# Group norm, self-attention with output projection, and residual over eight images

A Trainium2 kernel in raw Bass, and a series of changes to it. Each change is traced through the code, then its result is given.

Each of the eight images is normalised per group, projected to queries, keys and values, passed through attention of 1024 pixels by 1024 pixels, projected again and added to the residual. Queries and keys are split into a high and a low part, and a row of -1.0 in `keys_guard` against a row of maxima in `queries_lo` subtracts each query's maximum inside the score matmuls. The tensor engine writes PSUM (`scores`, `wide`, `attn`, `misc`); scalar takes exponentials and copies, vector does statistics, splits, maxima and the final scaling, gpsimd sums the probabilities, and sync moves data. Every engine runs a prologue, image 0, a `Fori` loop over images 1 to 4, and three peeled images, preparing image b + 1 or b + 2 while image b is attended. Nothing is scheduled automatically: counting semaphores such as `fills_done`, `coef_made` and `inv_done` order every hand-over, and buffers named with `u` alternate by image parity.

## The reference

~~~python
import numpy as np
import jax
import jax.numpy as jnp
def _softmax(x, axis=-1):
    return jax.nn.softmax(x, axis=axis)
def _gelu(x):
    return jax.nn.gelu(x, approximate=True)
def _silu(x):
    return jax.nn.silu(x)
def _sigmoid(x):
    return jax.nn.sigmoid(x)
def _layernorm(x, axis=-1, eps=1e-05):
    m = jnp.mean(x, axis=axis, keepdims=True)
    v = jnp.var(x, axis=axis, keepdims=True)
    return (x - m) / jnp.sqrt(v + eps)
def _scatter_add(tgt, idx, src, axis=0):
    return tgt.at[idx].add(src)
def _segment_sum(src, seg, n):
    return jax.ops.segment_sum(src, seg, n)
kernel_name = 'mk_conv_seq_d1_conv_nhwc128_r2_e515cf'
def setup_inputs(seed: int=0):
    np.random.seed(seed)
    _w = jnp.asarray
    def _rec_inputs():
        import jax
        import jax.numpy as jnp
        _gk = jax.random.key(seed)
        x = -0.0002928 + 1 * jax.random.normal(jax.random.fold_in(_gk, 1), (8, 32, 32, 64), jnp.float32)
        return x
    x = _rec_inputs()
    def _L0_conv_setup():
        import jax, jax.numpy as jnp
        import numpy as np
        GROUPS = 8
        EPS = 1e-05
        def group_norm(x, gamma, beta):
            B, H, W, C = x.shape
            g = GROUPS
            xg = x.reshape(B, H, W, g, C // g)
            mean = jnp.mean(xg, axis=(1, 2, 4), keepdims=True)
            var = jnp.var(xg, axis=(1, 2, 4), keepdims=True)
            xg = (xg - mean) / jnp.sqrt(var + EPS)
            return gamma * xg.reshape(B, H, W, C) + beta
        key = jax.random.key(seed)
        ks = jax.random.split(key, 6)
        B, H, W, C = (8, 32, 32, 64)
        s = 1.0 / np.sqrt(C)
        return {'x': jax.random.normal(ks[0], (B, H, W, C), jnp.float32), 'gamma': jnp.ones((C,), jnp.float32), 'beta': jnp.zeros((C,), jnp.float32), 'wq': jax.random.normal(ks[1], (C, C), jnp.float32) * s, 'bq': jnp.zeros((C,), jnp.float32), 'wk': jax.random.normal(ks[2], (C, C), jnp.float32) * s, 'bk': jnp.zeros((C,), jnp.float32), 'wv': jax.random.normal(ks[3], (C, C), jnp.float32) * s, 'bv': jnp.zeros((C,), jnp.float32), 'wp': jax.random.normal(ks[4], (C, C), jnp.float32) * s, 'bp': jnp.zeros((C,), jnp.float32)}
    _L0_conv_all = _L0_conv_setup()
    _L0_conv_in = {k: v for k, v in _L0_conv_all.items() if k in ('gamma', 'beta', 'wq', 'bq', 'wk', 'bk', 'wv', 'bv', 'wp', 'bp')}
    del _L0_conv_all
    return {'x': x, 'L0_conv_gamma': _L0_conv_in['gamma'], 'L0_conv_beta': _L0_conv_in['beta'], 'L0_conv_wq': _L0_conv_in['wq'], 'L0_conv_bq': _L0_conv_in['bq'], 'L0_conv_wk': _L0_conv_in['wk'], 'L0_conv_bk': _L0_conv_in['bk'], 'L0_conv_wv': _L0_conv_in['wv'], 'L0_conv_bv': _L0_conv_in['bv'], 'L0_conv_wp': _L0_conv_in['wp'], 'L0_conv_bp': _L0_conv_in['bp']}
def reference(x, L0_conv_gamma, L0_conv_beta, L0_conv_wq, L0_conv_bq, L0_conv_wk, L0_conv_bk, L0_conv_wv, L0_conv_bv, L0_conv_wp, L0_conv_bp):
    import jax
    import jax.numpy as jnp
    def _L0_conv_ref(x, gamma, beta, wq, bq, wk, bk, wv, bv, wp, bp):
        import jax, jax.numpy as jnp
        import numpy as np
        GROUPS = 8
        EPS = 1e-05
        def group_norm(x, gamma, beta):
            B, H, W, C = x.shape
            g = GROUPS
            xg = x.reshape(B, H, W, g, C // g)
            mean = jnp.mean(xg, axis=(1, 2, 4), keepdims=True)
            var = jnp.var(xg, axis=(1, 2, 4), keepdims=True)
            xg = (xg - mean) / jnp.sqrt(var + EPS)
            return gamma * xg.reshape(B, H, W, C) + beta
        B, H, W, C = x.shape
        scale = jnp.asarray(C, jnp.float32) ** (-0.5)
        xn = group_norm(x, gamma, beta)
        N = H * W
        xf = xn.reshape(B, N, C)
        q = xf @ wq + bq
        k = xf @ wk + bk
        v = xf @ wv + bv
        attn = jnp.einsum('bnc,bmc->bnm', q, k) * scale
        attn = jax.nn.softmax(attn, axis=-1)
        out = jnp.einsum('bnm,bmc->bnc', attn, v)
        out = out @ wp + bp
        return (xf + out).reshape(B, H, W, C)
    def _gn(v, G=32, eps=1e-05):
        B_, H_, W_, C_ = v.shape
        g = v.reshape(B_, H_, W_, G, C_ // G)
        m = jnp.mean(g, axis=(1, 2, 4), keepdims=True)
        s = jnp.var(g, axis=(1, 2, 4), keepdims=True)
        return ((g - m) / jnp.sqrt(s + eps)).reshape(v.shape)
    def _ln_c(v, eps=1e-06):
        m = jnp.mean(v, axis=-1, keepdims=True)
        s = jnp.var(v, axis=-1, keepdims=True)
        return (v - m) / jnp.sqrt(s + eps)
    def _ln_t(v, eps=1e-05):
        m = jnp.mean(v, axis=-1, keepdims=True)
        s = jnp.var(v, axis=-1, keepdims=True)
        return (v - m) / jnp.sqrt(s + eps)
    def _to_tokens(v):
        B_, H_, W_, C_ = v.shape
        return v.reshape(B_, H_ * W_, C_)
    def _from_tokens(t, like):
        return t.reshape(like.shape)
    x = _L0_conv_ref(x, L0_conv_gamma, L0_conv_beta, L0_conv_wq, L0_conv_bq, L0_conv_wk, L0_conv_bk, L0_conv_wv, L0_conv_bv, L0_conv_wp, L0_conv_bp)
    return x
_drawn_inputs = setup_inputs
def setup_inputs(seed=0):
    import zlib
    import numpy as np
    out = dict(_drawn_inputs(seed))
    spreads = {'L0_conv_gamma': (1.0, 0.2),
     'L0_conv_beta': (0.0, 0.1),
     'L0_conv_bq': (0.0, 0.562),
     'L0_conv_bk': (0.0, 0.8),
     'L0_conv_bv': (0.0, 0.1),
     'L0_conv_bp': (0.0, 0.1)}
    factors = {}
    for name, (base, spread) in spreads.items():
        noise = np.random.default_rng([zlib.crc32(name.encode()), seed]).standard_normal(out[name].shape)
        drawn = base * np.exp(spread * noise) if base else spread * noise
        out[name] = jnp.asarray(drawn.astype(out[name].dtype))
    for name, factor in factors.items():
        out[name] = (out[name] * factor).astype(out[name].dtype)
    return out
~~~

## The kernel

This version passes the check below.

~~~python
import numpy as np
import concourse.bass as bass
from concourse import mybir
from contextlib import ExitStack
def attention_block(nc, x, gamma, beta, wq, bq, wk, bk, wv, bv, wp, bp, identity_in, group_mean_in, out):
    fp32 = mybir.dt.float32
    fp32r = mybir.dt.float32r
    ALU = mybir.AluOpType
    ACT = mybir.ActivationFunctionType
    AX = mybir.AxisListType
    BATCH, HEIGHT, WIDTH, C = x.shape
    PIXELS = HEIGHT * WIDTH
    P = 128
    T = PIXELS // P
    HALF = PIXELS // 2
    PAIRS = T // 2
    SCALE = float(C) ** -0.5
    EPS = 1e-5
    E_RING = 4
    DMA = 16
    FILLS = 10
    MOVES = 6
    x_nat = x.rearrange("b h w c -> b (h w) c").rearrange("b (p t) c -> b p (t c)", p=P)
    out_nat = out.rearrange("b h w c -> b (h w) c").rearrange("b (p t) c -> b p (t c)", p=P)
    def column(v):
        return v.rearrange("(c o) -> c o", o=1)
    def row(v):
        return v.rearrange("(o c) -> o c", o=1)
    ctx = ExitStack()
    with ctx:
        def sb(name, shape, dt=fp32):
            return ctx.enter_context(nc.sbuf_tensor(name, shape, dt))
        def ps(name, shape):
            return ctx.enter_context(nc.psum_tensor(name, shape, fp32))
        def sem(name):
            return ctx.enter_context(nc.semaphore(name))
        identity = sb("identity", [P, P])
        group_mean = sb("group_mean", [P, P])
        ones = sb("ones", [P, P])
        w_qk = sb("w_qk", [P, P])
        w_v2 = sb("w_v2", [P, P])
        w_p2 = sb("w_p2", [P, P])
        gamma_col = sb("gamma_col", [P, 1])
        beta_col = sb("beta_col", [C, 1])
        beta_wide = sb("beta_wide", [C, P])
        bias_qk_in = sb("bias_qk_in", [P, 1])
        bias_qk = sb("bias_qk", [P, 1])
        row_bv = sb("row_bv", [1, C])
        row_bp = sb("row_bp", [1, C])
        row_beta = sb("row_beta", [1, C])
        bias_v = sb("bias_v", [P, C])
        bias_out = sb("bias_out", [P, C])
        x_in = [sb(f"x_in{u}", [P, T * C]) for u in range(2)]
        x_T = sb("x_T", [P, HALF])
        xn_T = sb("xn_T", [P, HALF])
        bn6 = sb("bn6", [P, 6])
        part_means = bn6[:, 1:6:3]
        part_moments = bn6[:, 2:6:3]
        group_mean_of = sb("group_mean_of", [P, 1])
        mean_diff = sb("mean_diff", [P, 2])
        var_terms = sb("var_terms", [P, 4])
        var_eps = sb("var_eps", [P, 1])
        minus_half = sb("minus_half", [P, 1])
        rstd = sb("rstd", [P, 1])
        gain = sb("gain", [P, 1])
        diag = sb("diag", [C, 2, C])
        residual = sb("residual", [P, BATCH * T * C])
        centred = sb("centred", [P, T * C])
        scaled = sb("scaled", [P, T * C])
        hi = sb("hi", [P, PIXELS], fp32r)
        lo = sb("lo", [P, PIXELS], fp32r)
        queries_hi = [sb(f"queries_hi{u}", [P, PIXELS], fp32r) for u in range(2)]
        queries_lo = [sb(f"queries_lo{u}", [P, PIXELS], fp32r) for u in range(2)]
        keys_hilo = [sb(f"keys_hilo{u}", [P, PIXELS], fp32r) for u in range(2)]
        keys_guard = [sb(f"keys_guard{u}", [P, PIXELS], fp32r) for u in range(2)]
        values = [sb(f"values{u}", [P, T * C]) for u in range(2)]
        chunk_max = sb("chunk_max", [P, T])
        max_T = sb("max_T", [T, P], fp32r)
        probs = [sb(f"probs{k}", [P, PIXELS]) for k in range(E_RING)]
        prob_sum = [sb(f"prob_sum{u}", [P, PIXELS]) for u in range(2)]
        attn_T = sb("attn_T", [P, HALF])
        inv_den = sb("inv_den", [P, T])
        y_mul = sb("y_mul", [P, T * C])
        y_out = [sb(f"y_out{u}", [P, T * C]) for u in range(2)]
        scores = ps("scores", [P, PIXELS])
        wide = [ps(f"wide{k}", [P, PIXELS]) for k in range(2)]
        attn = ps("attn", [P, HALF])
        misc = ps("misc", [P, HALF])
        weights_in = sem("weights_in")
        x_loaded = [sem(f"x_loaded{u}") for u in range(2)]
        stacks_moved = sem("stacks_moved")
        max_placed = sem("max_placed")
        y_stored = [sem(f"y_stored{u}") for u in range(2)]
        fills_done = sem("fills_done")
        beta_wide_done = sem("beta_wide_done")
        biases_made = sem("biases_made")
        biases_done = sem("biases_done")
        xT_made = sem("xT_made")
        xT_copied = sem("xT_copied")
        bn_done = sem("bn_done")
        moments_done = sem("moments_done")
        mean_made = sem("mean_made")
        mean_done = sem("mean_done")
        diff_done = sem("diff_done")
        diff2_done = sem("diff2_done")
        var_made = sem("var_made")
        var_done = sem("var_done")
        rstd_done = sem("rstd_done")
        gain_done = sem("gain_done")
        xnT_done = sem("xnT_done")
        diag_done = sem("diag_done")
        coef_made = sem("coef_made")
        centred_done = sem("centred_done")
        scaled_done = sem("scaled_done")
        residual_done = sem("residual_done")
        qk_made = sem("qk_made")
        hi_done = sem("hi_done")
        lo_done = sem("lo_done")
        v_made = sem("v_made")
        values_done = sem("values_done")
        wide_made = sem("wide_made")
        max_done = sem("max_done")
        maxT_made = sem("maxT_made")
        maxT_done = sem("maxT_done")
        scores_made = sem("scores_made")
        exp_done = sem("exp_done")
        pv_done = sem("pv_done")
        sum_done = sem("sum_done")
        attnT_done = sem("attnT_done")
        y_made = sem("y_made")
        den_made = sem("den_made")
        inv_done = sem("inv_done")
        y_mul_done = sem("y_mul_done")
        y_done = sem("y_done")
        def per_channel(ap):
            return ap.unsqueeze(1).to_broadcast([P, T, C])
        def pixels(ap):
            return ap.rearrange("p (t c) -> p t c", t=T)
        FIRST, LOOP_FROM, LOOP_TO = 0, 1, BATCH - 3
        def all_images(eng, prologue, image):
            prologue()
            image(FIRST, FIRST % 2, prior=False, nxt=True, after=True)
            with eng.Fori(LOOP_FROM, LOOP_TO, 2) as b:
                image(b, LOOP_FROM % 2, prior=True, nxt=True, after=True)
                image(b + 1, (LOOP_FROM + 1) % 2, prior=True, nxt=True, after=True)
            image(BATCH - 3, (BATCH - 3) % 2, prior=True, nxt=True, after=True)
            image(BATCH - 2, (BATCH - 2) % 2, prior=True, nxt=True, after=False)
            image(BATCH - 1, (BATCH - 1) % 2, prior=True, nxt=False, after=False)
        block = ctx.enter_context(nc.Block())
        @block.sync
        def _(sp):
            def load_x(b, u):
                sp.dma_start(x_in[u][:, :], x_nat[bass.ds(b, 1)].rearrange("o p f -> (o p) f")).then_inc(x_loaded[u], DMA)
            def stack(p, u):
                sp.wait_ge(hi_done, 2 * p + 2)
                sp.dma_start(queries_hi[u][0:C, :].bitcast(fp32), hi[0:C, :].bitcast(fp32)).then_inc(stacks_moved, DMA)
                sp.dma_start(queries_hi[u][C:P, :].bitcast(fp32), hi[0:C, :].bitcast(fp32)).then_inc(stacks_moved, DMA)
                sp.dma_start(keys_hilo[u][0:C, :].bitcast(fp32), hi[C:P, :].bitcast(fp32)).then_inc(stacks_moved, DMA)
                sp.wait_ge(lo_done, 2 * p + 2)
                sp.dma_start(keys_hilo[u][C:P, :].bitcast(fp32), lo[C:P, :].bitcast(fp32)).then_inc(stacks_moved, DMA)
                sp.dma_start(keys_guard[u][0:C, :].bitcast(fp32), hi[C:P, :].bitcast(fp32)).then_inc(stacks_moved, DMA)
                sp.dma_start(queries_lo[u][0:C, :].bitcast(fp32), lo[0:C, :].bitcast(fp32)).then_inc(stacks_moved, DMA)
            def place_max(p, u):
                sp.wait_ge(maxT_done, p + 1)
                sp.dma_start(queries_lo[u][C:C + 1, :].bitcast(fp32).rearrange("o (t q) -> o t q", t=T),
                             max_T[:, :].bitcast(fp32)).then_inc(max_placed, DMA)
            def store(b, u):
                sp.wait_ge(y_done, b + 1)
                sp.dma_start(out_nat[bass.ds(b, 1)].rearrange("o p f -> (o p) f"), y_out[u][:, :]).then_inc(y_stored[u], DMA)
            def prologue():
                load_x(0, 0)
                sp.dma_start(identity[:, :], identity_in).then_inc(weights_in, DMA)
                sp.dma_start(group_mean[:, :], group_mean_in).then_inc(weights_in, DMA)
                load_x(1, 1)
                sp.wait_ge(fills_done, FILLS)
                stack(0, 0)
                place_max(0, 0)
            def image(b, u, prior, nxt, after):
                if after:
                    sp.wait_ge(centred_done, b + 1)
                    load_x(b + 2, u)
                if nxt:
                    stack(b + 1, 1 - u)
                if prior:
                    store(b - 1, 1 - u)
                if nxt:
                    place_max(b + 1, 1 - u)
            all_images(sp, prologue, image)
            store(BATCH - 1, (BATCH - 1) % 2)
            for u in range(2):
                sp.wait_ge(y_stored[u], DMA * (BATCH // 2))
        @block.gpsimd
        def _(pool):
            def rstd_of(s):
                pool.wait_ge(var_done, s + 1)
                if not isinstance(s, int) or s > 0:
                    pool.wait_ge(gain_done, s)
                nc.gpsimd.tensor_tensor(rstd[:, :], var_eps[:, :], minus_half[:, :], ALU.pow).then_inc(rstd_done, 1)
            def prologue():
                pool.wait_ge(fills_done, FILLS)
                rstd_of(0)
                rstd_of(1)
            def image(b, u, prior, nxt, after):
                for i in range(1, T):
                    pool.wait_ge(exp_done, 2 * T * b + 2 * i + 2)
                    if i == 1:
                        if not (isinstance(b, int) and b < 2):
                            pool.wait_ge(den_made, b - 1)
                        first = probs[0]
                    else:
                        pool.wait_ge(sum_done, (T - 1) * b + i - 1)
                        first = prob_sum[u]
                    nc.gpsimd.tensor_tensor(prob_sum[u][:, :], first[:, :], probs[i % E_RING][:, :],
                                            ALU.add).then_inc(sum_done, 1)
                    if i == 5 and after:
                        rstd_of(b + 2)
            all_images(pool, prologue, image)
        @block.scalar
        def _(act):
            def copy_xT(s):
                act.wait_ge(xT_made, s + 1)
                if not isinstance(s, int) or s > 0:
                    act.wait_ge(xnT_done, s)
                nc.scalar.copy(x_T[:, :], misc[:, :]).then_inc(xT_copied, 1)
            def split_hi(p):
                for h in range(2):
                    act.wait_ge(qk_made, 2 * p + h + 1)
                    if h == 0 and (not isinstance(p, int) or p > 0):
                        act.wait_ge(stacks_moved, MOVES * DMA * p)
                    nc.scalar.activation(hi[:, h * HALF:(h + 1) * HALF], wide[0][:, h * HALF:(h + 1) * HALF],
                                         ACT.Identity, bias=bias_qk[:, 0:1]).then_inc(hi_done, 1)
            def copy_attn(b):
                act.wait_ge(pv_done, T * b + T)
                if not isinstance(b, int) or b > 0:
                    act.wait_ge(y_made, b)
                nc.scalar.copy(attn_T[:, :], attn[:, :]).then_inc(attnT_done, 1)
            def prologue():
                act.dma_start(w_qk[0:C, 0:C], wq).then_inc(weights_in, DMA)
                act.dma_start(w_qk[0:C, C:P], wk).then_inc(weights_in, DMA)
                act.dma_start(w_qk[C:P, 0:C], wq).then_inc(weights_in, DMA)
                act.dma_start(w_qk[C:P, C:P], wk).then_inc(weights_in, DMA)
                act.dma_start(beta_col[:, :], column(beta)).then_inc(weights_in, DMA)
                act.dma_start(gamma_col[0:C, :], column(gamma)).then_inc(weights_in, DMA)
                act.dma_start(gamma_col[C:P, :], column(gamma)).then_inc(weights_in, DMA)
                act.dma_start(bias_qk_in[0:C, :], column(bq)).then_inc(weights_in, DMA)
                act.dma_start(bias_qk_in[C:P, :], column(bk)).then_inc(weights_in, DMA)
                act.wait_ge(fills_done, FILLS)
                act.dma_start(w_v2[0:C, 0:C], wv).then_inc(weights_in, DMA)
                act.dma_start(w_v2[C:P, C:P], wv).then_inc(weights_in, DMA)
                act.dma_start(w_p2[0:C, 0:C], wp).then_inc(weights_in, DMA)
                act.dma_start(w_p2[C:P, C:P], wp).then_inc(weights_in, DMA)
                act.dma_start(row_bv[:, :], row(bv)).then_inc(weights_in, DMA)
                act.dma_start(row_bp[:, :], row(bp)).then_inc(weights_in, DMA)
                act.dma_start(row_beta[:, :], row(beta)).then_inc(weights_in, DMA)
                copy_xT(0)
                act.wait_ge(biases_done, 3)
                split_hi(0)
                copy_xT(1)
            def image(b, u, prior, nxt, after):
                for i in range(T):
                    for h in range(2):
                        act.wait_ge(scores_made, 2 * T * b + 2 * i + h + 1)
                        if i >= E_RING:
                            act.wait_ge(pv_done, T * b + i - E_RING + 1)
                            act.wait_ge(sum_done, (T - 1) * b + max(i - E_RING, 1))
                        elif prior:
                            act.wait_ge(pv_done, T * b + i - E_RING + 1)
                            act.wait_ge(sum_done, (T - 1) * b + i - E_RING + 1)
                        nc.scalar.activation(probs[i % E_RING][:, h * HALF:(h + 1) * HALF],
                                             scores[:, h * HALF:(h + 1) * HALF], ACT.Exp,
                                             scale=SCALE).then_inc(exp_done, 1)
                    if i == 0:
                        if nxt:
                            split_hi(b + 1)
                        if prior:
                            copy_attn(b - 1)
                    if i == 2 and after:
                        copy_xT(b + 2)
            all_images(act, prologue, image)
            copy_attn(BATCH - 1)
        @block.vector
        def _(dve):
            def has_prior(b):
                return not isinstance(b, int) or b > 0
            def part_statistics(s):
                dve.wait_ge(xT_copied, s + 1)
                if has_prior(s):
                    dve.wait_ge(var_made, s)
                nc.vector.bn_stats(bn6[:, :], x_T[:, :]).then_inc(bn_done, 1)
                dve.wait_ge(bn_done, s + 1)
                nc.vector.tensor_scalar(var_terms[:, 2:4], part_moments, 2.0 / HALF, EPS, ALU.mult,
                                        ALU.add).then_inc(moments_done, 1)
            def mean_differences(s):
                dve.wait_ge(mean_made, s + 1)
                nc.vector.reduce_sum(group_mean_of[:, :], misc[:, 0:2], AX.X).then_inc(mean_done, 1)
                dve.wait_ge(mean_done, s + 1)
                nc.vector.tensor_scalar(mean_diff[:, :], part_means, group_mean_of[:, 0:1], None,
                                        ALU.subtract).then_inc(diff_done, 1)
                dve.wait_ge(diff_done, s + 1)
                nc.vector.tensor_tensor(var_terms[:, 0:2], mean_diff[:, :], mean_diff[:, :],
                                        ALU.mult).then_inc(diff2_done, 1)
            def variance(s):
                dve.wait_ge(var_made, s + 1)
                nc.vector.reduce_sum(var_eps[:, :], misc[:, 0:4], AX.X).then_inc(var_done, 1)
            def normalise(s, u):
                dve.wait_ge(rstd_done, s + 1)
                nc.vector.tensor_tensor(gain[:, :], rstd[:, :], gamma_col[:, :], ALU.mult).then_inc(gain_done, 1)
                dve.wait_ge(gain_done, s + 1)
                if has_prior(s):
                    dve.wait_ge(coef_made, s)
                nc.vector.tensor_scalar(diag[:, 0, :], identity[0:C, 0:C], gain[0:C, 0:1], None, ALU.mult)
                nc.vector.tensor_scalar(diag[:, 1, :], identity[0:C, 0:C], group_mean_of[0:C, 0:1], None,
                                        ALU.mult).then_inc(diag_done, 1)
                if has_prior(s):
                    dve.wait_ge(v_made, s)
                nc.vector.tensor_scalar(xn_T[:, :], x_T[:, :], group_mean_of[:, 0:1], gain[:, 0:1],
                                        ALU.subtract, ALU.mult).then_inc(xnT_done, 1)
            def residual_of(s, u):
                dve.wait_ge(coef_made, s + 1)
                nc.vector.tensor_tensor(pixels(centred[:, :]), pixels(x_in[u][:, :]), per_channel(misc[:, C:2 * C]),
                                        ALU.subtract).then_inc(centred_done, 1)
                dve.wait_ge(centred_done, s + 1)
                nc.vector.tensor_tensor(pixels(scaled[:, :]), pixels(centred[:, :]), per_channel(misc[:, 0:C]),
                                        ALU.mult).then_inc(scaled_done, 1)
                dve.wait_ge(scaled_done, s + 1)
                nc.vector.tensor_tensor(pixels(residual[:, bass.ds(s * (T * C), T * C)]), pixels(scaled[:, :]),
                                        per_channel(bias_out[:, :]), ALU.add).then_inc(residual_done, 1)
            def split_lo(p):
                for h in range(2):
                    half = slice(h * HALF, (h + 1) * HALF)
                    dve.wait_ge(hi_done, 2 * p + h + 1)
                    if h == 0 and has_prior(p):
                        dve.wait_ge(stacks_moved, MOVES * DMA * p)
                    nc.vector.scalar_tensor_tensor(lo[:, half], wide[0][:, half], bias_qk[:, 0:1],
                                                   hi[:, half].bitcast(fp32), ALU.add,
                                                   ALU.subtract).then_inc(lo_done, 1)
            def make_values(p, u):
                dve.wait_ge(v_made, p + 1)
                if not (isinstance(p, int) and p < 2):
                    dve.wait_ge(pv_done, T * (p - 1))
                nc.vector.tensor_tensor(pixels(values[u][:, :]), pixels(misc[:, :]), per_channel(bias_v[:, :]),
                                        ALU.add).then_inc(values_done, 1)
            def reduce_chunk(p, j):
                dve.wait_ge(wide_made, T * p + j + 1)
                if j == 0 and has_prior(p):
                    dve.wait_ge(maxT_made, p)
                nc.vector.reduce_max(chunk_max[:, j:j + 1], wide[j % 2][:, :], AX.X).then_inc(max_done, 1)
            def copy_maxT(p):
                dve.wait_ge(maxT_made, p + 1)
                if has_prior(p):
                    dve.wait_ge(max_placed, DMA * p)
                nc.vector.tensor_copy(max_T[:, :], misc[0:T, 0:P]).then_inc(maxT_done, 1)
            def finish(b, u):
                dve.wait_ge(den_made, b + 1)
                nc.vector.reciprocal(inv_den[:, :], wide[1][:, 0:T]).then_inc(inv_done, 1)
                dve.wait_ge(inv_done, b + 1)
                dve.wait_ge(y_made, b + 1)
                nc.vector.tensor_tensor(pixels(y_mul[:, :]), pixels(misc[:, :]),
                                        inv_den[:, :].unsqueeze(2).to_broadcast([P, T, C]),
                                        ALU.mult).then_inc(y_mul_done, 1)
                dve.wait_ge(y_mul_done, b + 1)
                if not (isinstance(b, int) and b < 2):
                    dve.wait_ge(y_stored[u], (b - u) * (DMA // 2))
                nc.vector.tensor_tensor(y_out[u][:, :], y_mul[:, :], residual[:, bass.ds(b * (T * C), T * C)],
                                        ALU.add).then_inc(y_done, 1)
            def prologue():
                nc.vector.memset(ones[:, :], 1.0).then_inc(fills_done, 1)
                nc.vector.memset(minus_half[:, :], -0.5).then_inc(fills_done, 1)
                nc.vector.memset(w_v2[:, :], 0.0).then_inc(fills_done, 1)
                nc.vector.memset(w_p2[:, :], 0.0).then_inc(fills_done, 1)
                for u in range(2):
                    nc.vector.memset(queries_lo[u][C:P, :].bitcast(fp32), 0.0).then_inc(fills_done, 1)
                    nc.vector.memset(keys_guard[u][C:P, :].bitcast(fp32), 0.0).then_inc(fills_done, 1)
                dve.wait_ge(fills_done, 8)
                nc.vector.memset(keys_guard[0][C:C + 1, :].bitcast(fp32), -1.0).then_inc(fills_done, 1)
                nc.vector.memset(keys_guard[1][C:C + 1, :].bitcast(fp32), -1.0).then_inc(fills_done, 1)
                part_statistics(0)
                dve.wait_ge(weights_in, DMA * 18)
                nc.vector.tensor_copy(beta_wide[:, :], beta_col[:, 0:1].to_broadcast([C, P])).then_inc(beta_wide_done, 1)
                mean_differences(0)
                variance(0)
                normalise(0, 0)
                dve.wait_ge(biases_made, 1)
                nc.vector.tensor_tensor(bias_qk[:, :], attn[:, 0:1], bias_qk_in[:, :], ALU.add).then_inc(biases_done, 1)
                nc.vector.tensor_copy(bias_v[:, :], attn[:, C:2 * C]).then_inc(biases_done, 1)
                nc.vector.tensor_copy(bias_out[:, :], attn[:, 2 * C:3 * C]).then_inc(biases_done, 1)
                dve.wait_ge(biases_done, 3)
                residual_of(0, 0)
                split_lo(0)
                make_values(0, 0)
                part_statistics(1)
                mean_differences(1)
                variance(1)
                normalise(1, 1)
                residual_of(1, 1)
                for j in range(T):
                    reduce_chunk(0, j)
                copy_maxT(0)
            def image(b, u, prior, nxt, after):
                if nxt:
                    split_lo(b + 1)
                    make_values(b + 1, 1 - u)
                if prior:
                    finish(b - 1, 1 - u)
                if nxt:
                    reduce_chunk(b + 1, 0)
                    reduce_chunk(b + 1, 1)
                    if after:
                        part_statistics(b + 2)
                    reduce_chunk(b + 1, 2)
                    if after:
                        mean_differences(b + 2)
                    reduce_chunk(b + 1, 3)
                    reduce_chunk(b + 1, 4)
                    if after:
                        variance(b + 2)
                    reduce_chunk(b + 1, 5)
                    reduce_chunk(b + 1, 6)
                    reduce_chunk(b + 1, 7)
                    copy_maxT(b + 1)
                if after:
                    normalise(b + 2, u)
                    residual_of(b + 2, u)
            all_images(dve, prologue, image)
            finish(BATCH - 1, (BATCH - 1) % 2)
        @block.tensor
        def _(pe):
            def has_prior(b):
                return not isinstance(b, int) or b > 0
            def transpose_x(s, u, loads):
                pe.wait_ge(x_loaded[u], loads)
                for tt in range(PAIRS):
                    last = nc.tensor.transpose(misc[:, tt * P:(tt + 1) * P], x_in[u][:, tt * P:(tt + 1) * P],
                                               identity[:, :])
                last.then_inc(xT_made, 1)
            def group_means(s):
                pe.wait_ge(bn_done, s + 1)
                nc.tensor.matmul(misc[:, 0:2], group_mean[:, :], part_means, start=True,
                                 stop=True).then_inc(mean_made, 1)
            def group_variances(s):
                pe.wait_ge(moments_done, s + 1)
                pe.wait_ge(diff2_done, s + 1)
                nc.tensor.matmul(misc[:, 0:4], group_mean[:, :], var_terms[:, :], start=True,
                                 stop=True).then_inc(var_made, 1)
            def coefficients(s):
                pe.wait_ge(diag_done, s + 1)
                nc.tensor.matmul(misc[:, 0:2 * C], ones[0:C, :], diag[:, :, :].rearrange("p a c -> p (a c)"),
                                 start=True, stop=True).then_inc(coef_made, 1)
            def project_qk(p):
                pe.wait_ge(xnT_done, p + 1)
                for tp in range(2):
                    nc.tensor.matmul(wide[0][:, tp * HALF:(tp + 1) * HALF], w_qk[tp * C:(tp + 1) * C, :],
                                     xn_T[tp * C:(tp + 1) * C, :], start=True, stop=True).then_inc(qk_made, 1)
            def project_v(p):
                pe.wait_ge(scaled_done, p + 1)
                if has_prior(p):
                    pe.wait_ge(maxT_done, p)
                for tt in range(PAIRS):
                    last = nc.tensor.matmul(misc[:, tt * P:(tt + 1) * P], xn_T[:, tt * P:(tt + 1) * P], w_v2[:, :],
                                            start=True, stop=True)
                last.then_inc(v_made, 1)
            def max_chunk(p, u, j):
                if j == 0:
                    pe.wait_ge(stacks_moved, MOVES * DMA * (p + 1))
                    pe.wait_ge(lo_done, 2 * p + 2)
                elif j == 1:
                    if has_prior(p - 1 if isinstance(p, int) else p):
                        pe.wait_ge(inv_done, p - 1)
                else:
                    pe.wait_ge(max_done, T * p + j - 1)
                for h in range(2):
                    last = nc.tensor.matmul(wide[j % 2][:, h * HALF:(h + 1) * HALF],
                                            queries_hi[u][:, j * P:(j + 1) * P],
                                            keys_hilo[u][:, h * HALF:(h + 1) * HALF], start=True, stop=True)
                last.then_inc(wide_made, 1)
            def transpose_max(p):
                pe.wait_ge(max_done, T * p + T)
                nc.tensor.matmul(misc[0:T, 0:P], chunk_max[:, :], identity[:, :], start=True,
                                 stop=True).then_inc(maxT_made, 1)
            def score_tile(b, u, i):
                if i == 0:
                    pe.wait_ge(max_placed, DMA * (b + 1))
                for h in range(2):
                    half = slice(h * HALF, (h + 1) * HALF)
                    if i > 0:
                        pe.wait_ge(exp_done, 2 * T * b + 2 * i - 1 + h)
                    elif has_prior(b):
                        pe.wait_ge(exp_done, 2 * T * b - 1 + h)
                    nc.tensor.matmul(scores[:, half], keys_hilo[u][:, i * P:(i + 1) * P], queries_hi[u][:, half],
                                     start=True, stop=False)
                    nc.tensor.matmul(scores[:, half], keys_guard[u][:, i * P:(i + 1) * P], queries_lo[u][:, half],
                                     start=False, stop=True).then_inc(scores_made, 1)
            def weigh_values(b, u, i):
                tp, tt = divmod(i, PAIRS)
                v = values[u][:, (2 * tt + tp) * C:(2 * tt + tp + 1) * C]
                pe.wait_ge(exp_done, 2 * T * b + 2 * i + 2)
                if i == 0:
                    pe.wait_ge(values_done, b + 1)
                    if has_prior(b):
                        pe.wait_ge(attnT_done, b)
                nc.tensor.matmul(attn[0:C, :], v, probs[i % E_RING][:, 0:HALF], start=(i == 0), stop=(i == T - 1),
                                 skip_group_check=True)
                nc.tensor.matmul(attn[C:P, :], v, probs[i % E_RING][:, HALF:PIXELS], start=(i == 0),
                                 stop=(i == T - 1), skip_group_check=True).then_inc(pv_done, 1)
            def project_out(b):
                pe.wait_ge(attnT_done, b + 1)
                for tt in range(PAIRS):
                    last = nc.tensor.matmul(misc[:, tt * P:(tt + 1) * P], attn_T[:, tt * P:(tt + 1) * P], w_p2[:, :],
                                            start=True, stop=True)
                last.then_inc(y_made, 1)
            def denominators(b, u):
                pe.wait_ge(sum_done, (T - 1) * (b + 1))
                for j in range(T):
                    tp, tt = divmod(j, PAIRS)
                    last = nc.tensor.matmul(wide[1][:, 2 * tt + tp:2 * tt + tp + 1],
                                            prob_sum[u][:, j * P:(j + 1) * P], ones[:, 0:1], start=True, stop=True)
                last.then_inc(den_made, 1)
            def prologue():
                pe.wait_ge(weights_in, DMA * 18)
                pe.wait_ge(fills_done, FILLS)
                transpose_x(0, 0, DMA)
                pe.wait_ge(beta_wide_done, 1)
                nc.tensor.matmul(attn[:, 0:1], w_qk[0:C, :], beta_col[:, :], start=True, stop=True)
                nc.tensor.matmul(attn[:, C:2 * C], beta_wide[:, :], w_v2[0:C, 0:C], start=True, stop=False)
                nc.tensor.matmul(attn[:, C:2 * C], ones[0:1, :], row_bv[:, :], start=False, stop=True)
                nc.tensor.matmul(attn[:, 2 * C:3 * C], ones[0:1, :], row_beta[:, :], start=True, stop=False)
                nc.tensor.matmul(attn[:, 2 * C:3 * C], ones[0:1, :], row_bp[:, :], start=False,
                                 stop=True).then_inc(biases_made, 1)
                group_means(0)
                group_variances(0)
                coefficients(0)
                project_qk(0)
                project_v(0)
                pe.wait_ge(values_done, 1)
                transpose_x(1, 1, DMA)
                group_means(1)
                group_variances(1)
                coefficients(1)
                for j in range(T):
                    max_chunk(0, 0, j)
                pe.wait_ge(scaled_done, 2)
                transpose_max(0)
            def image(b, u, prior, nxt, after):
                v = 1 - u
                score_tile(b, u, 0)
                if nxt:
                    project_qk(b + 1)
                if prior:
                    weigh_values(b - 1, v, T - 1)
                if nxt:
                    project_v(b + 1)
                score_tile(b, u, 1)
                if prior:
                    if nxt:
                        pe.wait_ge(values_done, b + 2)
                    project_out(b - 1)
                    if nxt:
                        pe.wait_ge(lo_done, 2 * (b + 1) + 2)
                    denominators(b - 1, v)
                weigh_values(b, u, 0)
                for i in range(2, T):
                    score_tile(b, u, i)
                    if nxt and i < 6:
                        max_chunk(b + 1, v, 2 * (i - 2))
                    if after and i == 2:
                        if prior:
                            pe.wait_ge(y_mul_done, b)
                        else:
                            pe.wait_ge(values_done, b + 2)
                        transpose_x(b + 2, u, (b - u) * (DMA // 2) + 2 * DMA)
                    if after and i == 3:
                        group_means(b + 2)
                    if after and i == 4:
                        group_variances(b + 2)
                    if nxt and i == 6:
                        if after:
                            pe.wait_ge(var_done, b + 3)
                        transpose_max(b + 1)
                    if after and i == 7:
                        pe.wait_ge(maxT_done, b + 2)
                        coefficients(b + 2)
                    weigh_values(b, u, i - 1)
                    if nxt and i < 6:
                        max_chunk(b + 1, v, 2 * (i - 2) + 1)
            all_images(pe, prologue, image)
            weigh_values(BATCH - 1, (BATCH - 1) % 2, T - 1)
            pe.wait_ge(inv_done, BATCH - 1)
            denominators(BATCH - 1, (BATCH - 1) % 2)
            pe.wait_ge(y_mul_done, BATCH - 1)
            project_out(BATCH - 1)
_INS = ["x", "L0_conv_gamma", "L0_conv_beta", "L0_conv_wq", "L0_conv_bq", "L0_conv_wk", "L0_conv_bk",
        "L0_conv_wv", "L0_conv_bv", "L0_conv_wp", "L0_conv_bp"]
def kernel(**inputs):
    import numpy as _np
    import concourse.bacc as _bacc
    from concourse import mybir as _mybir
    from concourse.bass_utils import run_bass_kernel_spmd as _run
    nc = _bacc.Bacc("TRN2", target_bir_lowering=False, num_devices=1)
    arrays, args = {}, []
    for name in _INS:
        a = _np.ascontiguousarray(inputs[name])
        arrays[f"in_{name}_dram"] = a
        args.append(nc.dram_tensor(f"in_{name}_dram", a.shape, _mybir.dt.from_np(a.dtype), kind="ExternalInput").ap())
    channels = inputs["x"].shape[-1]
    width = channels // 8
    group = (_np.arange(2 * channels) % channels) // width
    constants = {"identity": _np.eye(2 * channels, dtype=_np.float32),
                 "group_mean": (group[:, None] == group[None, :]).astype(_np.float32) / _np.float32(4 * width)}
    for name, a in constants.items():
        arrays[f"const_{name}_dram"] = a
        args.append(nc.dram_tensor(f"const_{name}_dram", a.shape, _mybir.dt.float32, kind="ExternalInput").ap())
    shape = inputs["x"].shape
    out = nc.dram_tensor("out_0_dram", shape, _mybir.dt.float32, kind="ExternalOutput").ap()
    attention_block(nc, *args, out)
    r = _run(nc, [arrays], core_ids=[0])
    return r.results[0]["out_0_dram"]
~~~

## The check

Each version is built for the chip and then run in the instruction-level simulator with its race detector on. The run must end, and the outputs must be finite and agree with the reference within bounds. A version can fail by a data race (a PSUM bank conflict among them), a semaphore race, a deadlock, NaN or inf, wrong values, a read of memory that it has not written, or a refusal by the build. The simulator fills memory that was never written with NaN and refuses most reads of bytes that still belong to an earlier tile.

## Change 1, to the kernel above

~~~diff
--- before.py
+++ after.py
@@ -370,10 +370,12 @@
                 nc.vector.memset(w_p2[:, :], 0.0).then_inc(fills_done, 1)
                 for u in range(2):
                     nc.vector.memset(queries_lo[u][C:P, :].bitcast(fp32), 0.0).then_inc(fills_done, 1)
-                    nc.vector.memset(keys_guard[u][C:P, :].bitcast(fp32), 0.0).then_inc(fills_done, 1)
-                dve.wait_ge(fills_done, 8)
+                    nc.vector.memset(keys_guard[u][C:P, :].bitcast(fp32), 0.0)
+                dve.wait_ge(fills_done, 6)
                 nc.vector.memset(keys_guard[0][C:C + 1, :].bitcast(fp32), -1.0).then_inc(fills_done, 1)
                 nc.vector.memset(keys_guard[1][C:C + 1, :].bitcast(fp32), -1.0).then_inc(fills_done, 1)
+                dve.wait_ge(fills_done, 8)
+                nc.vector.memset(max_T[:, :].bitcast(fp32), 0.0).then_inc(fills_done, 1)
                 part_statistics(0)
                 dve.wait_ge(weights_in, DMA * 18)
                 nc.vector.tensor_copy(beta_wide[:, :], beta_col[:, 0:1].to_broadcast([C, P])).then_inc(beta_wide_done, 1)
~~~

The zero memsets of `keys_guard` no longer increment `fills_done`, the wait before the -1.0 memsets drops to 6, and a zero memset of `max_T` with its own increment follows a new wait for 8. Two things are to be checked: whether each zero memset of `keys_guard[u]` completes before row `C` is rewritten, and whether the increments of `fills_done` add up to `FILLS`.

The memsets that raise `fills_done` before the first wait are those of `ones`, `minus_half`, `w_v2`, `w_p2`, `queries_lo[0]` and `queries_lo[1]`. They are the 1st, 2nd, 3rd, 4th, 5th and 7th instructions of the vector queue. The zero memset of `keys_guard[0]` is the 6th, and that of `keys_guard[1]` is the 8th.

`dve.wait_ge(fills_done, 6)` passes when the 7th instruction completes. The vector queue is strict FIFO, so this covers `keys_guard[0]`. The 8th instruction lies behind the sixth increment and raises nothing. The -1.0 memset of `keys_guard[1][C:C + 1, :]` then rewrites row 64, which the zero memset of rows 64 to 127 also writes, with no wait that stands for that memset. The two writes are a data race.

The increments now total 6 + 2 + 1 = 9, while four engines wait for `FILLS` = 10, so they would also never get past that wait. The race comes first: it lies at the vector engine's 10th instruction, which needs no other engine, whereas a deadlock appears only once everything has stopped.

Verdict: it fails with a data race.

Result: the version failed with a data race.

~~~text
RaceCondition: Single-core race (core 0)
WRITE(keys_guard1) without proper synchronization with prior op WRITE(keys_guard1) which is DVE instruction #8, but this WRITE is only synchronized with DVE instructions through #7.
Prior Instruction I-1028 : DVE Memset out=[dt.float32@keys_guard1_set+65536:[[1024, 64], [1, 1024]]] mode=Const constant=0 
Current Instruction I-1031 : DVE Memset out=[dt.float32@keys_guard1_set+65536:[[1024, 1], [1, 1024]]] mode=Const constant=3212836864  update:S[fills_done]++1
~~~

## Change 2, to the kernel above

~~~diff
--- before.py
+++ after.py
@@ -90,7 +90,7 @@
         x_loaded = [sem(f"x_loaded{u}") for u in range(2)]
         stacks_moved = sem("stacks_moved")
         max_placed = sem("max_placed")
-        y_stored = [sem(f"y_stored{u}") for u in range(2)]
+        y_freed = [sem(f"y_freed{u}") for u in range(2)]
         fills_done = sem("fills_done")
         beta_wide_done = sem("beta_wide_done")
         biases_made = sem("biases_made")
@@ -128,7 +128,7 @@
         sum_done = sem("sum_done")
         attnT_done = sem("attnT_done")
         y_made = sem("y_made")
-        den_made = sem("den_made")
+        sum_freed = sem("sum_freed")
         inv_done = sem("inv_done")
         y_mul_done = sem("y_mul_done")
         y_done = sem("y_done")
@@ -166,7 +166,7 @@
                              max_T[:, :].bitcast(fp32)).then_inc(max_placed, DMA)
             def store(b, u):
                 sp.wait_ge(y_done, b + 1)
-                sp.dma_start(out_nat[bass.ds(b, 1)].rearrange("o p f -> (o p) f"), y_out[u][:, :]).then_inc(y_stored[u], DMA)
+                sp.dma_start(out_nat[bass.ds(b, 1)].rearrange("o p f -> (o p) f"), y_out[u][:, :]).then_inc(y_freed[u], DMA)
             def prologue():
                 load_x(0, 0)
                 sp.dma_start(identity[:, :], identity_in).then_inc(weights_in, DMA)
@@ -188,7 +188,7 @@
             all_images(sp, prologue, image)
             store(BATCH - 1, (BATCH - 1) % 2)
             for u in range(2):
-                sp.wait_ge(y_stored[u], DMA * (BATCH // 2))
+                sp.wait_ge(y_freed[u], DMA * (BATCH // 2 + 1))
         @block.gpsimd
         def _(pool):
             def rstd_of(s):
@@ -204,8 +204,7 @@
                 for i in range(1, T):
                     pool.wait_ge(exp_done, 2 * T * b + 2 * i + 2)
                     if i == 1:
-                        if not (isinstance(b, int) and b < 2):
-                            pool.wait_ge(den_made, b - 1)
+                        pool.wait_ge(sum_freed, b + 1)
                         first = probs[0]
                     else:
                         pool.wait_ge(sum_done, (T - 1) * b + i - 1)
@@ -351,7 +350,7 @@
                     dve.wait_ge(max_placed, DMA * p)
                 nc.vector.tensor_copy(max_T[:, :], misc[0:T, 0:P]).then_inc(maxT_done, 1)
             def finish(b, u):
-                dve.wait_ge(den_made, b + 1)
+                dve.wait_ge(sum_freed, b + 3)
                 nc.vector.reciprocal(inv_den[:, :], wide[1][:, 0:T]).then_inc(inv_done, 1)
                 dve.wait_ge(inv_done, b + 1)
                 dve.wait_ge(y_made, b + 1)
@@ -359,12 +358,14 @@
                                         inv_den[:, :].unsqueeze(2).to_broadcast([P, T, C]),
                                         ALU.mult).then_inc(y_mul_done, 1)
                 dve.wait_ge(y_mul_done, b + 1)
-                if not (isinstance(b, int) and b < 2):
-                    dve.wait_ge(y_stored[u], (b - u) * (DMA // 2))
+                dve.wait_ge(y_freed[u], (b - u) * (DMA // 2) + DMA)
                 nc.vector.tensor_tensor(y_out[u][:, :], y_mul[:, :], residual[:, bass.ds(b * (T * C), T * C)],
                                         ALU.add).then_inc(y_done, 1)
             def prologue():
                 nc.vector.memset(ones[:, :], 1.0).then_inc(fills_done, 1)
+                nc.vector.memset(mean_diff[:, :], 0.0).then_inc(sum_freed, 2)
+                for u in range(2):
+                    nc.vector.memset(y_out[u][:, 0:1], 0.0).then_inc(y_freed[u], DMA)
                 nc.vector.memset(minus_half[:, :], -0.5).then_inc(fills_done, 1)
                 nc.vector.memset(w_v2[:, :], 0.0).then_inc(fills_done, 1)
                 nc.vector.memset(w_p2[:, :], 0.0).then_inc(fills_done, 1)
@@ -514,7 +515,7 @@
                     tp, tt = divmod(j, PAIRS)
                     last = nc.tensor.matmul(wide[1][:, 2 * tt + tp:2 * tt + tp + 1],
                                             prob_sum[u][:, j * P:(j + 1) * P], ones[:, 0:1], start=True, stop=True)
-                last.then_inc(den_made, 1)
+                last.then_inc(sum_freed, 1)
             def prologue():
                 pe.wait_ge(weights_in, DMA * 18)
                 pe.wait_ge(fills_done, FILLS)
~~~

The semaphores `y_stored` and `den_made` become `y_freed` and `sum_freed`, which memsets in the vector prologue raise by a starting amount, and the waits are renumbered and made unconditional. Two things are to be checked: whether every renumbered wait stands for the same finished store or `denominators` call as before, and whether the starting increments are ordered before those of the sync and tensor engines.

`y_freed[u]` starts with 16 from a memset, and each store adds 16. Before `finish(b, u)` writes `y_out[u]`, (b - u) / 2 stores of that slot have gone before, so `(b - u) * (DMA // 2) + DMA` means all of them plus the memset. Four stores per slot end at 80, which is `DMA * (BATCH // 2 + 1)`. `sum_freed` starts at 2, and each `denominators` call adds 1. `pool.wait_ge(sum_freed, b + 1)` is 2 + (b - 1): calls 0 to b - 2 are done, so `prob_sum[u]` is free; images 0 and 1 need only the memset. `dve.wait_ge(sum_freed, b + 3)` is 2 + (b + 1), which includes call b.

The starting memsets are instructions 2 to 4 of the vector queue, and the ten fills still number ten. The tensor prologue waits for `FILLS`, whose last increment lies behind them on that FIFO queue. `store(0, 0)` waits for `y_done` from `finish(0, 0)`, which has itself waited for 16 on `y_freed[0]`. No store or `denominators` increment can stand in for a starting one.

Verdict: it passes the check.

Result: the version passed the check.

## Change 3, to the kernel above

~~~diff
--- before.py
+++ after.py
@@ -584,7 +584,6 @@
                         max_chunk(b + 1, v, 2 * (i - 2) + 1)
             all_images(pe, prologue, image)
             weigh_values(BATCH - 1, (BATCH - 1) % 2, T - 1)
-            pe.wait_ge(inv_done, BATCH - 1)
             denominators(BATCH - 1, (BATCH - 1) % 2)
             pe.wait_ge(y_mul_done, BATCH - 1)
             project_out(BATCH - 1)
~~~

The tensor engine's wait on `inv_done` before the last call of `denominators` is removed. Two things are to be checked: whether the `reciprocal` in `finish(BATCH - 2)` has read `wide[1][:, 0:T]` before the last `denominators` writes those columns, and whether `finish(BATCH - 2)` has read `misc` before `project_out(BATCH - 1)` overwrites it.

In image 7 the tensor engine runs `denominators(6, 0)`, which fills `wide[1]` columns 0 to 7 and raises `den_made` to 7. On the vector engine `finish(6, 0)` waits for that 7, and its `reciprocal` reads `wide[1][:, 0:T]`. The last `denominators` call writes the same eight columns, in the same PSUM bank, after waiting only for `sum_done` at 7 * 8 = 56.

`sum_done` comes from gpsimd, which in image 7 waits on `exp_done` and on `den_made` at 6; the exponentials wait on `scores_made`, `pv_done` and `sum_done`. With `nxt` false, image 7 has no `max_chunk` and no `lo_done` wait, and its `max_placed` and `values_done` waits stand for vector work issued before `finish(6, 0)`. No path leads from the `reciprocal` back to the tensor engine, so write and read may meet; the Trainium skill's "PSUM — Partial Sum Buffer" page calls this a bank collision.

For `misc`, `pe.wait_ge(y_mul_done, BATCH - 1)` still precedes `project_out(BATCH - 1)`, so that read is ordered. It stands behind `denominators` and cannot protect `wide[1]`.

Verdict: it fails with a data race.

Result: the version failed with a data race.

~~~text
PsumBankConflict: PSUM bank conflict (core 0): PE WRITE(wide1) and the earlier DVE READ(wide1) both use PSUM bank 4, partitions 0-31, and nothing orders them: the earlier instruction is DVE instruction #233 and engine PE is only synchronized with DVE instructions through #232. Two engines may not access one 2048-byte PSUM bank within the same 32-partition quadrant at the same time, reads included and whether or not their bytes overlap (here partitions 0-127 on DVE and 0-127 on PE): the bank is one single-ported RAM per partition and the hardware does not arbitrate. On trn2 the NEFF runs to completion and NRT reports TRAINIUM_NC_ERROR_TYPE_PSUM_COLLISION (NRT_EXEC_COMPLETED_WITH_ERR, code 1004), a colliding read can return corrupted data and a colliding Activation or DVE write is mostly dropped; measured for every pairing of a PE write, an Activation read or write and a DVE read or write in one block, clean across quadrants and across banks. Order the two with a semaphore wait, or put them on different banks. (neuron-cc's scheduler fences such pairs, in a pass concourse does not run; Tile serializes the accesses to each PSUM bank.)
[cut]
~~~
